# A change to a kernel

A Trainium2 kernel in raw Bass. Each change is traced through the code before it is run; then its result is given, and at the end why.

## The inputs

From the reference program:

~~~python
kernel_name = 'mk_adaln_d2_jaxref_r8_86e89a'
~~~

The reference program's inputs, by name, type and shape:

~~~text
L0_attn_x: float32 [4, 512, 256]
L0_attn_lora_start_indices: int32 [4]
L0_attn_Wq: float32 [256, 256]
L0_attn_Aq: float32 [4, 16, 256]
L0_attn_Bq: float32 [4, 256, 16]
L0_attn_Wk: float32 [256, 256]
L0_attn_Ak: float32 [4, 16, 256]
L0_attn_Bk: float32 [4, 256, 16]
L0_attn_Wv: float32 [256, 256]
L0_attn_Av: float32 [4, 16, 256]
L0_attn_Bv: float32 [4, 256, 16]
L0_attn_Wo: float32 [256, 256]
L0_attn_Ao: float32 [4, 16, 256]
L0_attn_Bo: float32 [4, 256, 16]
L0_ffn_gate_w: float32 [16, 256]
L0_ffn_w_gate: float32 [16, 176, 256]
L0_ffn_w_up: float32 [16, 176, 256]
L0_ffn_w_down: float32 [16, 256, 176]
L0_c: float32 [4, 256]
L0_wmod: float32 [256, 1536]
L1_attn_mask: int32 [2, 1, 256]
L1_attn_in_proj_w: float32 [8512, 256]
L1_attn_conv_w: float32 [4352, 1, 4]
L1_attn_conv_b: float32 [4352]
L1_attn_A_log: float32 [64]
L1_attn_dt_bias: float32 [64]
L1_attn_D: float32 [64]
L1_attn_norm_w: float32 [4096]
L1_attn_out_proj_w: float32 [256, 4096]
L1_ffn_gate_w: float32 [256, 32]
L1_ffn_wg: float32 [32, 256, 96]
L1_ffn_wu: float32 [32, 256, 96]
L1_ffn_wd: float32 [32, 96, 256]
L1_ffn_sg: float32 [256, 192]
L1_ffn_su: float32 [256, 192]
L1_ffn_sd: float32 [192, 256]
L1_c: float32 [4, 256]
L1_wmod: float32 [256, 1536]
~~~

## The kernel

This version passes the check below. Parts that the changes do not touch are left out, as marked.

~~~python
from contextlib import ExitStack
import numpy as np
import concourse.bass as bass
from concourse import mybir
FP32 = mybir.dt.float32
F32R = mybir.dt.float32r
BF16 = mybir.dt.bfloat16
I32 = mybir.dt.int32
U32 = mybir.dt.uint32
ALU = mybir.AluOpType
ACT = mybir.ActivationFunctionType
AX = mybir.AxisListType
P = 128
D = 256
KD = D // P
GROUPS = 4
SEQ = 512
TT = SEQ // P
HEADS, DK = 16, 16
SLOT = 64
RANK, LORAS = 16, 4
EPS = 1e-5
NEG = -3.0e38
SSM_HEADS, SSM_P, SSM_N = 64, 64, 128
INNER = SSM_HEADS * SSM_P
FT = INNER // P
TAPS = 4
E0, TOP0, I0 = 16, 2, 176
E1, TOP1, I1, SHARED = 32, 6, 96, 192
NT = GROUPS * TT
TOKENS = GROUPS * SEQ
ROW = D + 2
Q0 = (TOKENS * TOP0 + E0 * (P - 1)) // P
Q1 = (TOKENS * TOP1 + E1 * (P - 1)) // P
SPREAD = 3
class Tally:
    def __init__(self, sem, base=0):
        self.sem, self.n, self.turn, self.each = sem, base, None, 0
    def add(self, ins):
        self.n += 1
        ins.then_inc(self.sem, 1)
    def now(self):
        return self.n if self.turn is None else self.turn * self.each + self.n
    def enter(self, turn, each):
        self.turn, self.each, self.first = turn, each, self.n
    def leave(self, turns):
        assert self.n - self.first == self.each, (self.n - self.first, self.each)
        self.turn, self.n = None, self.first + turns * self.each
def build(nc, io, order=("attn", "moe0", "ssm", "moe1")):
    ctx = ExitStack()
    with ctx:
        program(nc, io, ctx, order)
def program(nc, io, ctx, order):
    def sb(name, shape, dt=FP32, where=ctx):
        return where.enter_context(nc.sbuf_tensor(name, shape, dt))
    sems = {}
    def sem(name):
        if name not in sems:
            sems[name] = ctx.enter_context(nc.semaphore(name))
        return sems[name]
    bank = [ctx.enter_context(nc.psum_tensor(f"bank{i}", [P, 512], FP32)) for i in range(8)]
# ... lines 62 to 67 left out
    zero_r = sb("zero_r", [P, 512], BF16)
    ones_c = sb("ones_c", [P, 1])
    iota_e = sb("iota_e", [P, E1])
    stats = sb("stats", [P, GROUPS * TT, 6])
    mv = sb("mv", [P, GROUPS * TT, 2])
    rs = sb("rs", [P, 4, GROUPS * TT])
    xn = sb("xn", [P, TT, D])
    h32 = sb("h32", [P, KD, SEQ])
# ... lines 76 to 86 left out
    xs = [nc.dram_tensor(f"sorted_rows{l}", (q * P, ROW), FP32).ap() for l, q in enumerate((Q0, Q1))]
    wi_split = nc.dram_tensor("in_weights_split", (FT, P, 2, 2 * D), FP32).ap()
    wo_kept = nc.dram_tensor("out_weights_normed", (FT, P, D), FP32).ap()
    sums_kept = nc.dram_tensor("running_sums", (GROUPS * FT, 2 * SEQ), FP32).ap()
    sums = [[nc.dram_tensor(f"expert_sums{l}_{a}", (TOKENS + P, D), FP32).ap() for a in range(SPREAD)]
# ... lines 92 to 99 left out
        def __init__(self, e, name, chain):
            self.e, self.name, self.meet = e, name, Tally(met)
            self.own = Tally(chain) if chain is not None else None
            self.calls = {stage: Tally(None) for stage in ("norm",)}
            self.passes, self.waited = sem("waits_passed_" + name), False
        def together(self):
            if self.waited:
                self.passed()
            self.e.drain().then_inc(met, 1)
            self.meet.n += 4
            self.e.wait_ge(met, self.meet.now())
            self.passed()
        def passed(self):
            self.e.sem_inc(self.passes, 1)
            self.waited = False
        def step(self, ins):
            self.own.add(ins)
            self.e.wait_ge(self.own.sem, self.own.now())
            self.waited = True
        def call(self, stage):
            self.calls[stage].n += 1
            return self.calls[stage].now()
        def enter(self, turn, meets, steps, calls):
            self.meet.enter(turn, 4 * meets)
            for stage, tally in self.calls.items():
                tally.enter(turn, calls[stage])
            if self.own is not None:
                self.own.enter(turn, steps)
        def leave(self, turns):
            self.meet.leave(turns)
            for tally in self.calls.values():
                tally.leave(turns)
            if self.own is not None:
                self.own.leave(turns)
# ... lines 134 to 136 left out
    def norm_dve(v, b, layer, meanwhile=None, last=None):
# ... lines 138 to 145 left out
        v.e.wait_ge(s_dve, v.own.now())
        v.e.tensor_scalar(rs[:, 0, 0:TT], mv[:, 0:TT, 1], EPS, None, ALU.add).then_inc(n_var, 1)
        v.e.wait_ge(n_root, c)
        rsqrt_dve(v, TT)
        for i in range(TT):
            v.e.tensor_scalar(xn[:, i, :], x[:, bass.ds(b * TT + i, 1), :], mv[:, i, 0:1],
                              rs[:, 2, i:i + 1], ALU.subtract, ALU.mult).then_inc(n_rows, 1)
        if meanwhile:
            meanwhile()
# ... lines 155 to 167 left out
    def modulation(b, layer, half, k):
        return (mod_t[:, layer, 3 * half + 1, k, bass.ds(b, 1)], mod_t[:, layer, 3 * half + 0, k, bass.ds(b, 1)])
    def rsqrt_dve(v, n):
        v.step(v.e.reciprocal(rs[:, 2, 0:n], rs[:, 1, 0:n]))
        v.step(v.e.tensor_tensor(rs[:, 3, 0:n], rs[:, 0, 0:n], rs[:, 2, 0:n], ALU.mult))
        v.step(v.e.tensor_tensor(rs[:, 3, 0:n], rs[:, 3, 0:n], rs[:, 2, 0:n], ALU.mult))
        v.step(v.e.tensor_scalar(rs[:, 3, 0:n], rs[:, 3, 0:n], -0.5, 1.5, ALU.mult, ALU.add))
        v.step(v.e.tensor_tensor(rs[:, 2, 0:n], rs[:, 2, 0:n], rs[:, 3, 0:n], ALU.mult))
    def norm_act(a, b, layer, last=None):
        c = a.call("norm")
        hb_hi = mixer_rows[layer][0]
        a.e.wait_ge(n_var, c)
        a.e.activation(rs[:, 1, 0:TT], rs[:, 0, 0:TT], ACT.Sqrt).then_inc(n_root, 1)
        a.e.wait_ge(n_turned, c)
        for k in range(KD):
# ... lines 183 to 190 left out
    def norm_pe(t):
        c = t.call("norm")
        for i in range(TT):
            t.e.wait_ge(n_rows, c * TT + (i + 1 - TT))
            for k in range(KD):
                mm = t.e.transpose(bank[k][:, i * P:(i + 1) * P], xn[:, i, k * P:(k + 1) * P], ident[:, :])
        mm.then_inc(n_turned, 1)
        t.together()
    def norm_pool(g):
        g.call("norm")
        g.together()
    NORM_MEETS, NORM_STEPS = 1, TT * 2 + 5 + KD
    def token_major(banks, i):
        return banks[i // 2][:, (i % 2) * D:(i % 2 + 1) * D]
# ... lines 205 to 218 left out
    TAIL_MEETS, TAIL_STEPS = 1, 2 * TT
    ONE_GROUP = {"norm": 1}
# ... lines 221 to 244 left out
    FEATURES = [0, 1, 3, 4]
    FEATURE_BANK = [bank[0], bank[7]]
    GATE_BANKS = [(bank[1], bank[2]), (bank[3], bank[4]), (bank[5], bank[6]), (bank[1], bank[2])]
    MOD_UNITS = [("features", 0), ("gate", 0), ("gate", 1), ("features", 1), ("gate", 2), ("gate", 3)]
    def setup_sync(e):
        small = [(ct[:, :, :, :], io["ct"]), (gwf[:, :, :], io["gw"]), (ident[:, :], io["ident"]),
                 (ident_b[:, :], io["ident_b"]), (iota_e[:, :], io["iota_e"]), (tri_b[:, :], io["tri_b"]),
                 (iota_q[:, :], io["iota_q"]), (steps[:, :], io["steps"]), (tok[:, :], io["tok"]),
                 (blank[:, :], io["blank"])]
        assert SETUP_IN == 16 * len(small)
        for dst, src in small:
            e.dma_start(dst, src).then_inc(s_in, 16)
        for layer in range(2):
            e.dma_start(wmod[:, layer, :, :], io[f"wmod{layer}"]).then_inc(s_wmod[layer], 16)
        e.dma_start(x[:, :, :], io["x"].rearrange("b (i p) d -> p (b i) d", p=P)).then_inc(s_x_in, 16)
    SETUP_IN = 16 * 10
    SETUP_MEETS = 1
    def setup_dve(v):
        e = v.e
        v.own.add(e.memset(zero_b[:, :], 0.0))
        v.own.add(e.memset(zero_r[:, :], 0.0))
        v.own.add(e.memset(ones_c[:, :], 1.0))
        v.own.add(e.memset(ones_e[:, :], 1.0))
        v.own.add(e.memset(ones_b[:, :], 1.0))
# ... lines 269 to 274 left out
        for k in range(KD):
            e.tensor_copy(csb[:, k, :, :, :],
                          cs[:, k, :, :].unsqueeze(3).broadcast_to([P, 2, GROUPS, P])).then_inc(c_read, 1)
        for unit, (what, n) in enumerate(MOD_UNITS):
            if what == "features":
# ... lines 280 to 310 left out
    def setup_pool(g):
        g.together()
# ... lines 313 to 337 left out
    QKV = 3 * D
# ... lines 339 to 368 left out
    PER_GROUP, WKEPT = FT // GROUPS, 3
    s_atn = sem("attention_in")
    s_blank = [sem(f"scratch_blank{l}") for l in range(2)]
    BLANK = 16 * (1 + SPREAD)
    ATN_IN = 16 * 8
# ... lines 374 to 376 left out
    PROJ = (0, 6)
# ... lines 378 to 380 left out
    QOFF = [0, 128, 384, 768]
    UNITS = [[(3, 0)], [(0, 0), (2, 128)], [(1, 0)]]
    TUNITS = [[(0, 0)], [(1, 0), (3, 384)], [(2, 0)]]
    KOFF = {0: 0, 1: 512, 3: 896, 2: 1024}
    TOFF = [(0, 512), (512, 512), (1024, 256)]
    def attn_sync(e, over):
        loads = [(wt[:, :, :], io["wt"]), (la[:, :, :], io["la"]), (lb[:, :, :], io["lb"]),
                 (starts_i[:, :], io["starts"].rearrange("(o n) -> o n", o=1).broadcast_to([LORAS * RANK, LORAS])),
                 (own_id[:, :], io["own_id"]), (bnum[:, :, :], io["bnum"]), (trig[:, :, :, :], io["trig"]),
                 (mask_a[:, :], io["mask_a"])]
# ... lines 391 to 395 left out
        def blank_rows(layer, q):
            e.dma_start(xs[layer].rearrange("(q p) c -> p q c", p=P),
                        blank[:, :].unsqueeze(1).broadcast_to([P, q, ROW])).then_inc(s_blank[layer], 16)
        def blank_sums(layer):
            for a in range(SPREAD):
                e.dma_start(sums[layer][a].rearrange("(r p) d -> p r d", p=P),
                            blank[:, 0:D].unsqueeze(1).broadcast_to([P, NT + 1, D])).then_inc(s_blank[layer], 16)
        def load(f):
            u = f % 2
            if f >= 2:
                e.wait_ge(s_wlo, f - 1)
            e.dma_start(w_raw[:, u, 0:2 * D], io["wi"][f, :, :]).then_inc(s_wraw[u], 16)
            e.dma_start(w_raw[:, u, 2 * D:3 * D], io["wo"][f, :, :]).then_inc(s_wraw[u], 16)
# ... lines 409 to 424 left out
    def attn_dve(v):
# ... lines 426 to 429 left out
        v.step(e.tensor_tensor(cnt[:, :, :], bnum[:, :, :],
                               starts[:, :].unsqueeze(1).broadcast_to([LORAS * RANK, GROUPS, LORAS]), ALU.is_ge))
        v.step(e.tensor_reduce(pick[:, :], cnt[:, :, :], AX.X, ALU.add))
        v.step(e.tensor_scalar(pick[:, :], pick[:, :], -1.0, 0.0, ALU.add, ALU.max))
# ... lines 434 to 436 left out
        with e.Fori(0, GROUPS) as b:
# ... lines 438 to 440 left out
            def effective():
                e.wait_ge(w_ba, b + 1)
                for k in range(KD):
                    for n in range(2):
                        last = e.tensor_tensor(we[:, k, n * 512:(n + 1) * 512], bank[2 + 2 * k + n][:, :],
                                               wt[:, k, n * 512:(n + 1) * 512], ALU.add)
                last.then_inc(w_sum, 1)
            def effective_low():
                e.wait_ge(w_high, b + 1)
                v.own.add(e.tensor_tensor(we_lo[:, :, :], we[:, :, :], we_hi[:, :, :].bitcast(FP32), ALU.subtract))
            norm_dve(v, b, 0, effective, effective_low)
            for i in range(TT):
                g = b * TT + i
                qk = bank[PROJ[i % 2]][:, :].rearrange("p (h f two) -> p h f two", f=DK // 2, two=2)
                cos = trig[:, 0, i, :].unsqueeze(1).broadcast_to([P, 2 * HEADS, DK // 2])
                sin = trig[:, 1, i, :].unsqueeze(1).broadcast_to([P, 2 * HEADS, DK // 2])
                e.wait_ge(s_qkv, g + 1)
                e.wait_ge(s_dve, v.own.now())
# ... lines 459 to 490 left out
            for i in range(TT):
                src = bank[i][:, :].rearrange("p (h s) -> p h s", s=32)[:, :, 0:DK]
                v.own.add(e.tensor_tensor(on[:, i, :].rearrange("p (h s) -> p h s", s=DK), src,
                                          rsum[:, :, i:i + 1].broadcast_to([P, HEADS, DK]), ALU.mult))
            v.together()
            v.together()
# ... lines 497 to 504 left out
    def attn_evac(e, b, h, who):
        for u in ((0, 2), (1,))[who]:
            n = 3 * h + u
            e.wait_ge(s_turn, b * (3 * HEADS) + n + 1)
            if h >= 2:
                e.wait_ge(s_pv, b * HEADS + h - 1)
            off, size = TOFF[u]
            src, dst = bank[3 + u][:, 0:size], pt[:, h % 2, off:off + size]
            if who == 0:
                e.tensor_copy(dst, src).then_inc(s_ptev, 1)
            else:
                e.activation(dst, src, ACT.Copy).then_inc(sem("probs_out_act"), 1)
    ATTN_MEETS = NORM_MEETS + 1 + 2 + 2 + 1 + TAIL_MEETS
    ATTN_STEPS = (NORM_STEPS + 1 + 1 + TT * (2 + 1 + 3) + 1 + TT + KD
                  + TAIL_STEPS)
    def attn_act(a):
        e = a.e
        hb_hi, hb_lo = mixer_rows[0]
        with e.Fori(0, GROUPS) as b:
            a.enter(b, ATTN_MEETS, 0, ONE_GROUP)
            def effective_high():
                e.wait_ge(w_sum, b + 1)
                e.activation(we_hi[:, :, :], we[:, :, :], ACT.Copy).then_inc(w_high, 1)
            norm_act(a, b, 0, effective_high)
            def values(i):
                e.wait_ge(s_qkv, b * TT + i + 1)
                e.activation(vv[:, i, :, 0:DK], bank[PROJ[i % 2] + 1][:, 0:D].rearrange("p (h s) -> p h s", s=DK),
                             ACT.Copy).then_inc(s_vout, 1)
# ... lines 533 to 545 left out
            for h in range(HEADS):
                if h >= 2:
                    e.wait_ge(s_turn, b * (3 * HEADS) + 3 * (h - 1))
                for u, unit in enumerate(UNITS):
                    e.wait_ge(s_max, b * (3 * HEADS) + 3 * h + u + 1)
                    for q, col in unit:
                        w = P * (q + 1)
                        last = e.activation(pp[:, h % 2, QOFF[q]:QOFF[q] + w], bank[u][:, col:col + w], ACT.Exp,
                                            bias=nmax[:, h, q:q + 1], accum_out=ssum[:, h, q:q + 1])
                    last.then_inc(s_exp, 1)
# ... lines 556 to 570 left out
    def attn_out(e, b, g):
        e.wait_ge(s_pv, b * HEADS + 4 * g + 4)
        e.activation(ot[:, g, :], bank[6 + g % 2][:, :], ACT.Copy).then_inc(s_otev, 1)
# ... lines 574 to 701 left out
        def __init__(self, name, total):
            self.sem, self.base = sem(name), reached.get(name, 0)
            reached[name] = self.base + total
        def __call__(self, n):
            return self.sem, self.base + n
    def signal(name, total):
        return Signal(name, total)
    def experts(layer):
        name = f"experts{layer}"
        NE, TOP, F, Q = ((E0, TOP0, I0, Q0), (E1, TOP1, I1, Q1))[layer]
        SH = (0, NT)[layer]
        UNITS_ALL = SH + Q
        FW = (I0, SHARED)[layer]
        CD = (2, 1)[layer]
        FP = (P, I1)[layer]
        LOADED, TURNED, YIELDED, HALF = 8, 3, 5, NT // 2
# ... lines 718 to 747 left out
        WLOADS = 4
        LOADS = 2 * WLOADS + (2 if SH else 0)
        steps_of = ["LOGITS"] + ["SHIFTED"] * (layer == 0) + [
            "PROBS", "MASK", "RANK", "OWNER_COLUMN", "OWNER_ROW", "OWNER"]
        after = {what: n + 1 for n, what in enumerate(steps_of)}
# ... lines 753 to 765 left out
        B_T, B_G, B_A, B_Y = (bank[0], bank[1]), (bank[2], bank[3]), (bank[4], bank[5]), (bank[6], bank[7])
        def added(e, q):
            e.wait_ge(*s_add[q % SPREAD](16 * (q // SPREAD + 1)))
# ... lines 769 to 789 left out
        def pe(t):
            e = t.e
            def turn(b):
                e.wait_ge(*s_rows(b + 1))
                if b >= 2:
                    e.wait_ge(*s_ht(KD * (b - 1)))
                for i in range(TT):
                    for k in range(KD):
                        mm = e.transpose(bank[4 + 2 * (b % 2) + k][:, i * P:(i + 1) * P],
                                         xn_of[b % 2][:, i, k * P:(k + 1) * P], ident[:, :])
                mm.then_inc(s_turned.sem, 1)
# ... lines 801 to 823 left out
            for i in range(NT - 1):
                e.matmul(bank[3][:, (i + 1) * NE:n].rearrange("p (i e) -> p i e", e=NE), ones_b[:, :],
                         mask[:, i:i + 1, :].broadcast_to([P, NT - 1 - i, NE]), start=False, stop=(i == NT - 2),
                         skip_group_check=True)
            for i in range(NT):
# ... lines 829 to 836 left out
            def turn_tile(n):
                q = n - SH
                e.wait_ge(*s_xt[q % LOADED](16 * (q // LOADED + 1)))
                if q >= 2:
                    e.wait_ge(*s_xT(q - 1))
                for k in range(KD):
                    mm = e.transpose(B_T[q % 2][:, k * P:(k + 1) * P], xt[:, q % LOADED, k * P:(k + 1) * P],
                                     ident[:, :])
                mm.then_inc(s_t.sem, 1)
# ... lines 846 to 860 left out
            def turn_hidden(n):
                e.wait_ge(*s_act(n + 1))
                if n >= 2:
                    e.wait_ge(*s_aT(n - 1))
                if n < SH or CD == 2:
                    f = SHARED if n < SH else F
                    e.transpose(B_A[n % 2][:, 0:P], act_t[:, n % 2, 0:P], ident[:, :])
                    mm = e.transpose(B_A[n % 2][:, P:2 * P], act_t[:, n % 2, f - P:f], ident[:, :])
                else:
                    mm = e.transpose(B_A[n % 2][0:F, 0:P], act_t[:, n % 2, 0:F], ident[:, :])
                mm.then_inc(s_at.sem, 1)
# ... lines 872 to 897 left out
        def act(a):
            e = a.e
            e.wait_ge(*s_var(1))
            e.activation(rs[:, 1, :], rs[:, 0, :], ACT.Sqrt).then_inc(s_root.sem, 1)
            for b in range(GROUPS):
                e.wait_ge(*s_turned(b + 1))
# ... lines 904 to 907 left out
            if layer == 0:
                e.wait_ge(*s_route(after["SHIFTED"]))
                e.activation(pr, pr, ACT.Exp).then_inc(s_route.sem, 1)
            else:
                e.wait_ge(*s_route(after["LOGITS"]))
                e.activation(pr, flat_rows(bank[2][:, 0:NT * NE]), ACT.Exp, scale=-1.0).then_inc(s_route.sem, 1)
            for pair in range(NT // 2):
                e.wait_ge(*s_back(pair + 1))
                e.activation(rows[:, 2 * pair:2 * pair + 2, 0:D],
                             bank[pair % 2][:, :].rearrange("p (i d) -> p i d", i=2), ACT.Copy).then_inc(s_rowed.sem, 1)
            def turned_out(n):
                q = n - SH
                e.wait_ge(*s_t(q + 1))
                if q >= TURNED:
                    e.wait_ge(*s_gu(n - TURNED + 1))
                e.activation(xT[:, q % TURNED, :, :], B_T[q % 2][:, 0:D].rearrange("p (k t) -> p k t", k=KD),
                             ACT.Copy).then_inc(s_xT.sem, 1)
            def tanh(n):
                f = SHARED if n < SH else F
                e.wait_ge(*s_gu(n + 1))
                if n >= 2:
                    e.wait_ge(*s_sg(n - 1))
                e.activation(th[:, n % 2, 0:f], B_G[n % 2][:, 0:f], ACT.Tanh, scale=0.5).then_inc(s_th.sem, 1)
            def yielded(n):
                q = n - SH
                e.wait_ge(*s_y(n + 1))
                if q >= YIELDED:
                    added(e, q - YIELDED)
                e.activation(yo[:, q % YIELDED, :], B_Y[n % 2][:, 0:D], ACT.Identity,
                             scale=xt[:, q % LOADED, D:D + 1]).then_inc(s_yo.sem, 1)
# ... lines 938 to 970 left out
        def dve(v):
# ... lines 972 to 978 left out
            e.wait_ge(s_dve, v.own.now())
            e.tensor_scalar(rs[:, 0, :], mv[:, :, 1], EPS, None, ALU.add).then_inc(s_var.sem, 1)
            e.wait_ge(*s_root(1))
            rsqrt_dve(v, NT)
            for b in range(GROUPS):
                if b >= 2:
                    e.wait_ge(*s_turned(b - 1))
                for i in range(b * TT, (b + 1) * TT):
                    last = e.tensor_scalar(xn_of[b % 2][:, i - b * TT, :], x[:, i, :], mv[:, i, 0:1],
                                           rs[:, 2, i:i + 1], ALU.subtract, ALU.mult)
                last.then_inc(s_rows.sem, 1)
            def every(col):
                return col.unsqueeze(2).broadcast_to([P, NT, NE])
            if layer == 0:
                logits = flat_rows(bank[2][:, 0:NT * NE])
# ... lines 994 to 1012 left out
            v.step(e.tensor_copy(top_f[:, :, :], top_i[:, :, :]))
            everyone = iota_e[:, 0:NE].unsqueeze(1).broadcast_to([P, NT, NE])
            for j in range(TOP):
                v.own.add(e.tensor_tensor(eqs[:, j, :, :], everyone,
                                          top_f[:, :, j:j + 1].broadcast_to([P, NT, NE]), ALU.is_equal))
            e.wait_ge(s_dve, v.own.now())
            for j in range(1, TOP):
# ... lines 1020 to 1027 left out
            v.step(e.tensor_scalar(wsum[:, 1, :], wsum[:, 1, :], 0.5, None, ALU.mult))
            e.tensor_tensor(tw[:, :, :], top[:, :, :], wsum[:, 1, :].unsqueeze(2).broadcast_to([P, NT, 8]),
                            ALU.mult).then_inc(s_tw.sem, 1)
            e.wait_ge(*s_route(after["RANK"]))
            v.step(e.tensor_tensor(over_steps, bank[4][:, 0:NE].unsqueeze(2).broadcast_to([P, NE, NT]),
                                   steps[:, :].unsqueeze(1).broadcast_to([P, NE, NT]), ALU.is_gt))
            v.step(e.tensor_reduce(ntile[:, 0:NE], over_steps, AX.X, ALU.add))
            v.step(e.tensor_tensor_scan(ended[:, 0:NE], ones_e[:, 0:NE], ntile[:, 0:NE], 0.0, ALU.mult, ALU.add))
            v.step(e.tensor_tensor(began[:, 0:NE], ended[:, 0:NE], ntile[:, 0:NE], ALU.subtract))
            v.step(e.scalar_tensor_tensor(out=place, in0=began[:, 0:NE].unsqueeze(1).broadcast_to([P, NT, NE]),
                                          scalar=float(P), in1=flat_rows(bank[3][:, 0:NT * NE]), op0=ALU.mult,
                                          op1=ALU.add))
# ... lines 1040 to 1049 left out
            def hidden(n):
                f = SHARED if n < SH else F
                e.wait_ge(*s_th(n + 1))
                e.scalar_tensor_tensor(out=sg[:, n % 2, 0:f], in0=th[:, n % 2, 0:f], scalar=1.0,
                                       in1=B_G[n % 2][:, 0:f], op0=ALU.add, op1=ALU.mult).then_inc(s_sg.sem, 1)
                e.wait_ge(*s_sg(n + 1))
                if n >= 2:
                    e.wait_ge(*s_at(n - 1))
                e.tensor_tensor(act_t[:, n % 2, 0:f], sg[:, n % 2, 0:f], B_G[n % 2][:, f:2 * f],
                                ALU.mult).then_inc(s_act.sem, 1)
            def turned_out(n):
                e.wait_ge(*s_at(n + 1))
                if n >= 2:
                    e.wait_ge(*s_y(n - 1))
                if n < SH or CD == 2:
                    e.tensor_copy(aT[:, n % 2, :, :].rearrange("p c t -> p (c t)"),
                                  B_A[n % 2][:, 0:2 * P]).then_inc(s_aT.sem, 1)
                else:
                    e.tensor_copy(aT[0:F, n % 2, 0, :], B_A[n % 2][0:F, 0:P]).then_inc(s_aT.sem, 1)
            def shared(n):
                e.wait_ge(*s_y(n + 1))
                tmp = picked_rows[:, n % 2, :]
                v.step(e.scalar_tensor_tensor(out=tmp, in0=B_Y[n % 2][:, 0:D], scalar=0.5,
                                              in1=gates[:, gate, n // TT, :], op0=ALU.mult, op1=ALU.mult))
                e.tensor_tensor(x[:, n, :], x[:, n, :], tmp, ALU.add).then_inc(s_sh.sem, 1)
            for s in range(-2, UNITS_ALL + 1):
                if 0 <= s + 1 < UNITS_ALL:
                    hidden(s + 1)
                if 0 <= s < UNITS_ALL:
                    turned_out(s)
                if 0 <= s - 1 < SH:
                    shared(s - 1)
            if SH:
                e.wait_ge(*s_sh(SH))
            for b in range(GROUPS):
                e.wait_ge(*s_got[b](16 * SPREAD))
                total = got[:, b, 0, :, :]
                for a in range(1, SPREAD):
                    v.step(e.tensor_tensor(total, total, got[:, b, a, :, :], ALU.add))
                v.step(e.tensor_tensor(total, total, gates[:, gate, b:b + 1, :].broadcast_to([P, TT, D]), ALU.mult))
                rows_b = x[:, b * TT:(b + 1) * TT, :]
                last = e.tensor_tensor(rows_b, rows_b, total, ALU.add)
                if layer == 1:
                    last.then_inc(s_final, 1)
            v.together()
        picked_rows = xn[:, 0:2, :]
        return (sync, act, pool, dve, pe), 4
    first_experts = experts(0)
    cw = sb("cw", [P, FT + 2, TAPS + 1])
    dsk = sb("dsk", [P, FT])
    a_neg = sb("a_neg", [P, 2])
    dtb = sb("dtb", [P, 2])
    mix, start, stream = ExitStack(), ExitStack(), ExitStack()
    NC, NB, U, BACK = TT, GROUPS * FT, 4, 4
    h_hi = sb("h_hi", [P, KD, TOKENS], F32R, where=mix)
    h_lo = sb("h_lo", [P, KD, TOKENS], F32R, where=mix)
    g_mat = sb("g_mat", [P, GROUPS, NC, P], where=mix)
    b_tok = sb("b_tok", [P, GROUPS, NC - 1, P], where=mix)
    c_t = sb("c_t", [P, GROUPS, NC - 1, P], where=mix)
    cum_tok = sb("cum_tok", [P, NC, 2, NB], where=mix)
    dt_tok = sb("dt_tok", [P, NC, 2, NB], where=mix)
    dec_tok = sb("dec_tok", [P, NC - 1, 2, NB], where=mix)
    e_tok = sb("e_tok", [P, NC - 1, 2, NB], where=mix)
    e_in = sb("e_in", [P, 2, NB, NC - 1], where=mix)
    wi = sb("wi", [P, U, 2, 2 * D], where=mix)
    wo = sb("wo", [P, 2, D], where=mix)
    wb = sb("wb", [P, 4, D], where=start)
    wb_hi = sb("wb_hi", [P, 4, D], F32R, where=start)
    wb_lo = sb("wb_lo", [P, 4, D], F32R, where=start)
    last_f = sb("last_f", [P, P], where=start)
    last_r = sb("last_r", [P, P], F32R, where=start)
    reset = sb("reset", [P, SEQ], where=start)
    dt_u = sb("dt_u", [P, 2, 2, SEQ], where=start)
    dt_v = sb("dt_v", [P, 2, 2, SEQ], where=start)
    dt_t = sb("dt_t", [P, 2, 2, SEQ], where=start)
    bc = sb("bc", [P, 2, 2, SEQ], where=start)
    th_bc = sb("th_bc", [P, 2, SEQ], where=start)
    ct_hi = sb("ct_hi", [P, NC, SSM_HEADS], F32R, where=start)
    ct_lo = sb("ct_lo", [P, NC, SSM_HEADS], F32R, where=start)
    keep = sb("keep", [P, SEQ], BF16, where=start)
    start.close()
    cv = sb("cv", [P, 2, SEQ], where=stream)
    thx, thg = sb("thx", [P, SEQ], where=stream), sb("thg", [P, SEQ], where=stream)
    xc = sb("xc", [P, U, SEQ], where=stream)
    sgt = sb("sgt", [P, U, SEQ], where=stream)
    l_mat = sb("l_mat", [P, U, 2, SEQ], where=stream)
    xdt = sb("xdt", [P, U, NC, P], where=stream)
    xdec = sb("xdec", [P, NC - 1, P], where=stream)
    st = sb("st", [P, 2, NC - 1, P], where=stream)
    y_off = sb("y_off", [P, NC - 1, P], where=stream)
    yd = sb("yd", [P, SEQ], where=stream)
    yg = sb("yg", [P, 2, SEQ], where=stream)
    sq = sb("sq", [P, SEQ], where=stream)
    m_mat = outs[:, :, :].rearrange("p (s h) t -> p s h t", s=2)
    total = gates[:, 0, :, :]
    sq_sum = gates[:, 1, :, :].rearrange("p (s a) d -> p s (a d)", s=2)
    stream.close()
    mix.close()
    s_ssm = sem("mixer_in")
    s_wi = [sem(f"in_weights_in{u}") for u in range(U)]
    s_wo = [sem(f"out_weights_in{u}") for u in range(2)]
    s_lb = [sem(f"running_in{u}") for u in range(U)]
    SSM_IN = 16 * 8
    SSM_MEETS = 2
    h32_of = (h32, outs[:, 2:4, :])
    p_var, p_root, p_rows, p_turned, p_high = [signal(n, count) for n, count in (
        ("variance", 1), ("root", 1), ("rows", GROUPS), ("turned", GROUPS), ("modulated", KD * GROUPS))]
    (p_full, p_low, g_wb, g_proj, g_dt, g_bias, g_abs, g_log, g_taps,
     g_tanh, g_cum, g_bc, g_turned, g_bc_out, g_ct, g_last, g_last_used, g_dec, g_out, g_masked) = [
        sem("mixer_" + n) for n in (
            "full", "low", "start_weights", "projected",
            "dt_in", "bc_bias", "minus_abs", "log", "bc_taps", "bc_tanh", "running_sums", "bc",
            "sums_turned", "bc_products", "sums_split", "last_sums", "last_sums_used", "decays", "start_out", "products_masked")]
    def mixer_rows_pe(e, b):
        e.wait_ge(*p_rows(b + 1))
        if b >= 2:
            e.wait_ge(p_full, KD * (b - 1))
            e.wait_ge(*p_high(KD * (b - 1)))
        for i in range(TT):
            for k in range(KD):
                mm = e.transpose(bank[4 + 2 * (b % 2) + k][:, i * P:(i + 1) * P],
                                 xn_of[b % 2][:, i, k * P:(k + 1) * P], ident[:, :])
        mm.then_inc(p_turned.sem, 1)
    def start_pe(e):
        def project(b):
            e.wait_ge(p_low, KD * (b + 1))
            if b == 0:
                e.wait_ge(g_wb, 3)
            for n, w in enumerate((2, 3, 0, 1)):
                if b and n == 0:
                    e.wait_ge(g_dt, 2 * b)
                if b and n == 2:
                    e.wait_ge(g_taps, b)
                m = 0
                for k in range(KD):
                    for l, r in ((wb_hi, h_hi), (wb_hi, h_lo), (wb_lo, h_hi)):
                        mm = e.matmul(bank[n][:, :], l[:, w, k * P:(k + 1) * P], r[:, k, b * SEQ:(b + 1) * SEQ],
                                      start=(m == 0), stop=(m == 3 * KD - 1))
                        m += 1
                mm.then_inc(g_proj, 1)
        def turn_sums(b):
            s = b % 2
            e.wait_ge(g_cum, b + 1)
            if b:
                e.wait_ge(g_out, 3 * b)
                e.wait_ge(g_ct, b)
                e.wait_ge(g_last_used, b)
            for c in range(NC):
                cols = slice(c * P, (c + 1) * P)
                for hh in range(2):
                    hc = slice((c * 2 + hh) * FT, (c * 2 + hh + 1) * FT)
                    e.transpose(bank[5][:, hc], dt_v[0:FT, s, hh, cols], ident[0:FT, 0:FT])
                    mm = e.transpose(bank[4][:, hc], dt_t[0:FT, s, hh, cols], ident[0:FT, 0:FT])
            mm.then_inc(g_turned, 1)
        def products(b):
            s = b % 2
            e.wait_ge(g_bc, b + 1)
            if b:
                e.wait_ge(g_out, 3 * b)
                e.wait_ge(g_masked, b)
            for c in range(NC):
                cols = slice(c * P, (c + 1) * P)
                e.matmul(bank[7][:, cols], bc[:, s, 0, cols], bc[:, s, 1, cols], start=True, stop=True)
            for c in range(NC - 1):
# ... lines 1214 to 1216 left out
        def last_sums(b):
            e.wait_ge(g_ct, b + 1)
            e.wait_ge(g_out, 3 * b + 1)
            n = NC * SSM_HEADS
            e.matmul(bank[4][:, n:2 * n], last_r[:, :], ct_hi[:, :, :].rearrange("p c h -> p (c h)"), start=True,
                     stop=False)
            e.matmul(bank[4][:, n:2 * n], last_r[:, :], ct_lo[:, :, :].rearrange("p c h -> p (c h)"), start=False,
                     stop=True).then_inc(g_last, 1)
# ... lines 1225 to 1240 left out
    def start_act(e):
        e.wait_ge(s_ssm, SSM_IN)
        e.activation(wb_hi[:, :, :], wb[:, :, :], ACT.Copy).then_inc(g_wb, 1)
        e.activation(a_neg[:, :], a_neg[:, :], ACT.Exp).then_inc(g_wb, 1)
        e.wait_ge(*p_var(1))
        e.activation(rs[:, 1, :], rs[:, 0, :], ACT.Sqrt).then_inc(p_root.sem, 1)
        def high(b):
            e.wait_ge(*p_turned(b + 1))
            for k in range(KD):
                scale, shift = modulation(b, 1, 0, k)
                if k == 1:
                    e.wait_ge(p_full, KD * b + 1)
                e.activation(h_hi[:, k, b * SEQ:(b + 1) * SEQ], bank[4 + 2 * (b % 2) + k][:, :], ACT.Identity,
                             bias=shift, scale=scale).then_inc(p_high.sem, 1)
# ... lines 1255 to 1268 left out
        def softplus(b):
            s = b % 2
            e.wait_ge(g_abs, 2 * b + 1)
            e.activation(dt_v[:, s, :, :], dt_v[:, s, :, :], ACT.Exp).then_inc(g_abs, 1)
            e.wait_ge(g_abs, 2 * b + 2)
            e.activation(dt_v[:, s, :, :], dt_v[:, s, :, :], ACT.Ln, bias=1.0).then_inc(g_log, 1)
        def tanh(b):
            e.wait_ge(g_taps, b + 1)
            if b:
                e.wait_ge(g_bc, b)
            for n in range(2):
                e.activation(th_bc[:, n, :], bc[:, b % 2, n, :], ACT.Tanh, scale=0.5).then_inc(g_tanh, 1)
        def tables(b):
# ... lines 1282 to 1291 left out
            e.activation(e_in[:, :, heads, 1:NC - 1],
                         bank[4][:, n:2 * n].rearrange("p (c h f) -> p h f c", c=NC, h=2)[:, :, :, 1:NC - 1],
                         ACT.Exp).then_inc(g_last_used, 1)
            e.activation(e_tok[:, :, :, heads],
                         cum_tok[:, 1:NC, :, heads], ACT.Exp)
            e.activation(dec_tok[:, :, :, heads], dec_tok[:, :, :, heads], ACT.Exp)
        high(0)
        high(1)
# ... lines 1300 to 1311 left out
    def start_dve(v):
# ... lines 1313 to 1320 left out
        e.wait_ge(s_dve, v.own.now())
        e.tensor_scalar(rs[:, 0, :], mv[:, :, 1], EPS, None, ALU.add).then_inc(p_var.sem, 1)
        e.wait_ge(g_wb, 2)
        e.tensor_tensor(wb_lo[:, :, :], wb[:, :, :], wb_hi[:, :, :].bitcast(FP32), ALU.subtract).then_inc(g_wb, 1)
# ... lines 1325 to 1329 left out
        def rows(b):
            if b >= 2:
                e.wait_ge(*p_turned(b - 1))
            for i in range(b * TT, (b + 1) * TT):
                last = e.tensor_scalar(xn_of[b % 2][:, i - b * TT, :], x[:, i, :], mv[:, i, 0:1],
                                       rs[:, 2, i:i + 1], ALU.subtract, ALU.mult)
            last.then_inc(p_rows.sem, 1)
        def full(b):
            e.wait_ge(*p_turned(b + 1))
            if b >= 2:
                e.wait_ge(p_low, KD * (b - 1))
            for k in (1, 0):
                if k == 0:
                    e.wait_ge(*p_high(KD * b + 1))
                scale, shift = modulation(b, 1, 0, k)
                e.tensor_scalar(h32_of[b % 2][:, k, :], bank[4 + 2 * (b % 2) + k][:, :], scale, shift, ALU.mult,
                                ALU.add).then_inc(p_full, 1)
        def minus_abs(b):
            s = b % 2
            e.wait_ge(g_dt, 2 * (b + 1))
            e.scalar_tensor_tensor(out=dt_v[:, s, :, :], in0=dt_u[:, s, :, :], scalar=-1.0, in1=dt_u[:, s, :, :],
                                   op0=ALU.mult, op1=ALU.min).then_inc(g_abs, 1)
# ... lines 1352 to 1364 left out
        def sums(b):
            s = b % 2
            e.wait_ge(g_log, b + 1)
            v.step(e.scalar_tensor_tensor(out=dt_t[:, s, :, :], in0=dt_u[:, s, :, :], scalar=0.0,
                                          in1=dt_v[:, s, :, :], op0=ALU.max, op1=ALU.add))
            for hh in range(2):
                v.own.add(e.tensor_scalar(dt_u[:, s, hh, :], dt_t[:, s, hh, :], a_neg[:, hh:hh + 1], None, ALU.mult))
            e.wait_ge(s_dve, v.own.now())
            for hh in range(2):
                last = e.tensor_tensor_scan(dt_v[:, s, hh, :], reset[:, :], dt_u[:, s, hh, :], 0.0, ALU.mult, ALU.add)
            last.then_inc(g_cum, 1)
        def silu(b):
            e.wait_ge(g_tanh, 2 * (b + 1))
            for w in range(2):
                last = e.scalar_tensor_tensor(out=bc[:, b % 2, w, :], in0=th_bc[:, w, :], scalar=1.0,
                                              in1=bc[:, b % 2, w, :], op0=ALU.add, op1=ALU.mult)
            last.then_inc(g_bc, 1)
# ... lines 1382 to 1394 left out
        def decays(b):
            s, n, heads = b % 2, NC * SSM_HEADS, slice(b * FT, (b + 1) * FT)
            e.wait_ge(g_last, b + 1)
            e.tensor_tensor(dec_tok[:, :, :, heads],
                            bank[4][:, n:2 * n].rearrange("p (c h f) -> p c h f", c=NC, h=2)[:, 0:NC - 1, :, :],
                            cum_tok[:, 0:NC - 1, :, heads],
                            ALU.subtract).then_inc(g_dec, 1)
# ... lines 1402 to 1421 left out
    def start_pool(e):
        for b in range(GROUPS):
            for k in range(KD):
                cols = slice(b * SEQ, (b + 1) * SEQ)
                e.wait_ge(p_full, KD * (b + 1))
                e.wait_ge(*p_high(KD * b + k + 1))
                e.tensor_tensor(h_lo[:, k, cols], h32_of[b % 2][:, k, :], h_hi[:, k, cols].bitcast(FP32),
                                ALU.subtract).then_inc(p_low, 1)
# ... lines 1430 to 1436 left out
    PSZ, PSX, PO, PT, PY = bank[2], (bank[3], bank[4]), bank[5], bank[6], bank[7]
    def done(g, each=1):
        return each * g + (each + BACK)
# ... lines 1440 to 1454 left out
        def run(b, it, u):
            step(en, [Tile(b, it, u, back) for back in range(BACK + 1)])
# ... lines 1457 to 1467 left out
    def mixer_sync(e, over):
# ... lines 1469 to 1476 left out
        def weights(f, slot):
            e.dma_start(wi[:, slot, :, :], wi_split[f, :, :, :]
                        .rearrange("o p a n -> p (o a) n")).then_inc(s_wi[slot], 16)
# ... lines 1480 to 1488 left out
        def step(_, tiles):
            w = tiles[0]
            if w.live:
# ... lines 1492 to 1495 left out
                e.dma_start(l_mat[:, w.four, :, :].rearrange("p h t -> p (h t)"),
                            sums_kept[bass.ds(w.g, 1), :].broadcast_to([P, 2 * SEQ])).then_inc(s_lb[w.four], 16)
            w = tiles[4]
            if w.live:
# ... lines 1500 to 1505 left out
        def project(w, dst, base, sem_done):
            n = 0
            for k in range(KD):
                cols = slice(base + k * P, base + (k + 1) * P)
                tok = slice(w.b * SEQ, (w.b + 1) * SEQ)
                hi, lo = [wi[:, w.four, part, cols].bitcast(F32R) for part in range(2)]
                for l, r in ((hi, h_hi), (hi, h_lo), (lo, h_hi)):
                    mm = e.matmul(dst[:, :], l, r[:, k, tok], start=(n == 0), stop=(n == 3 * KD - 1))
                    n += 1
            mm.then_inc(sem_done, 1)
# ... lines 1516 to 1564 left out
            for i in range(TT):
                mm = e.matmul(token_major((bank[0], bank[1]), i), yg[:, w.two, i * P:(i + 1) * P], wo[:, w.two, :],
                              start=False, stop=w.end, skip_group_check=True)
            mm.then_inc(s_o, 1)
    def mixer_pe_between(t, b):
        e = t.e
        e.wait_ge(s_evac, 2 * (b + 1))
        e.wait_ge(s_acc, done(b * FT + FT - 1))
        for i in range(TT):
            mm = e.matmul(bank[0][:, i:i + 1], sq_sum[:, b % 2, i * P:(i + 1) * P], ones_c[:, :], start=True, stop=True)
        mm.then_inc(s_ones, 1)
        if b + 1 < GROUPS:
            e.wait_ge(t_var, b + 1)
            for o in range(KD):
                e.matmul(bank[o][:, :], zero_b[:, :], zero_r[:, :], start=True, stop=False, skip_group_check=True)
    def mixer_act_step(a, tiles):
        e = a.e
        w = tiles[3]
        if w.live:
            e.wait_ge(s_off, done(w.g))
            e.wait_ge(s_y, done(w.g - 1))
            for c in range(NC - 1):
                for hh in range(2):
                    rows = slice(hh * SSM_P, (hh + 1) * SSM_P)
                    last = e.activation(y_off[:, c, rows], PO[:, c * P + hh * SSM_P:c * P + (hh + 1) * SSM_P],
                                        ACT.Identity, scale=e_tok[:, c, hh, bass.ds(w.g, 1)])
            last.then_inc(s_offs, 1)
        w = tiles[1]
        if w.live:
            e.wait_ge(s_lb[w.four], 16 + w.loaded_i)
            for hh in range(2):
                for c in range(NC):
                    part = l_mat[:, w.four, hh, c * P:(c + 1) * P]
                    last = e.activation(part, part, ACT.Relu, bias=cum_tok[:, c, hh, bass.ds(w.g, 1)], scale=-1.0)
            last.then_inc(s_diff, 1)
        w = tiles[0]
        if w.live:
            e.wait_ge(s_x, done(w.g))
            e.wait_ge(s_xc, done(w.g - 2))
            e.activation(cv[:, w.two, :], PSX[w.two][:, :], ACT.Identity, bias=cw[:, bass.ds(w.f, 1), TAPS],
                         scale=cw[:, bass.ds(w.f, 1), TAPS - 1]).then_inc(s_cv, 1)
        w = tiles[1]
        if w.live:
            e.wait_ge(s_diff, done(w.g))
            e.activation(l_mat[:, w.four, :, :], l_mat[:, w.four, :, :], ACT.Exp, scale=-1.0).then_inc(s_l, 1)
        w = tiles[4]
        if w.live:
            e.wait_ge(s_yg, done(w.g))
            e.wait_ge(s_acc, done(w.g - 1))
            e.activation(sq[:, :], yg[:, w.two, :], ACT.Square).then_inc(s_sq, 1)
        w = tiles[0]
        if w.live:
            e.wait_ge(s_tap, done(w.g, 3))
            e.wait_ge(s_xc, done(w.g - 1))
            e.activation(thx[:, :], cv[:, w.two, :], ACT.Tanh, scale=0.5).then_inc(s_thx, 1)
        w = tiles[0]
        if w.live:
            e.wait_ge(s_z, done(w.g))
            e.wait_ge(s_sg, done(w.g - 1))
            e.activation(thg[:, :], PSZ[:, :], ACT.Tanh, scale=0.5).then_inc(s_thz, 1)
    def mixer_act_between(a, b):
        e = a.e
        e.wait_ge(s_o, done(b * FT + FT - 1))
        if b:
            e.wait_ge(s_tailed, b)
        for o in range(KD):
            e.activation(total[:, 2 * o:2 * o + 2, :], bank[o][:, :].rearrange("p (i d) -> p i d", i=2),
                         ACT.Copy).then_inc(s_evac, 1)
        e.wait_ge(t_var, b + 1)
        e.activation(rs[:, 1, 0:TT], rs[:, 0, 0:TT], ACT.Sqrt).then_inc(t_root, 1)
    def mixer_dve_step(v, tiles):
        e = v.e
        w = tiles[2]
        if w.live:
            e.wait_ge(s_ss, done(w.g))
            e.wait_ge(s_off, done(w.g - 2))
            e.tensor_copy(st[:, w.two, 0, :], PT[:, 0:P]).then_inc(s_st, 1)
            for c in (1, 2):
                e.wait_ge(s_st, done(w.g, 3) + (c - 3))
                for hh in range(2):
                    cols = slice(hh * SSM_P, (hh + 1) * SSM_P)
                    last = e.scalar_tensor_tensor(out=st[:, w.two, c, cols], in0=st[:, w.two, c - 1, cols],
                                                  scalar=e_in[:, hh, bass.ds(w.g, 1), c],
                                                  in1=PT[:, c * P + hh * SSM_P:c * P + (hh + 1) * SSM_P],
                                                  op0=ALU.mult, op1=ALU.add)
                last.then_inc(s_st, 1)
        w = tiles[2]
        if w.live:
            mult_decay(v, w)
        w = tiles[1]
        if w.live:
            e.wait_ge(s_t, done(w.g))
            e.wait_ge(s_y, done(w.g - U))
            e.tensor_tensor(xdt[:, w.four, :, :].rearrange("p c (h f) -> p c h f", h=2),
                            PT[:, :].rearrange("p (c h f) -> p c h f", c=NC, h=2),
                            dt_tok[:, :, :, bass.ds(w.g, 1)].broadcast_to([P, NC, 2, SSM_P]),
                            ALU.mult).then_inc(s_xdt, 1)
        w = tiles[0]
        if w.live:
            e.wait_ge(s_cv, done(w.g))
            for n in range(1, TAPS):
                if n > 1:
                    e.wait_ge(s_tap, done(w.g, 3) + (n - 1 - 3))
                e.scalar_tensor_tensor(out=cv[:, w.two, n:SEQ], in0=PSX[w.two][:, 0:SEQ - n],
                                       scalar=cw[:, bass.ds(w.f, 1), TAPS - 1 - n], in1=cv[:, w.two, n:SEQ],
                                       op0=ALU.mult, op1=ALU.add).then_inc(s_tap, 1)
        w = tiles[3]
        if w.live:
            e.wait_ge(s_y, done(w.g))
            e.wait_ge(s_yg, done(w.g - 1))
            e.scalar_tensor_tensor(out=yd[:, :], in0=xc[:, w.four, :], scalar=dsk[:, bass.ds(w.f, 1)], in1=PY[:, :],
                                   op0=ALU.mult, op1=ALU.add).then_inc(s_yd, 1)
        w = tiles[0]
        if w.live:
            e.wait_ge(s_thx, done(w.g))
            e.wait_ge(s_yd, done(w.g - U))
            e.scalar_tensor_tensor(out=xc[:, w.four, :], in0=thx[:, :], scalar=1.0, in1=cv[:, w.two, :],
                                   op0=ALU.add, op1=ALU.mult).then_inc(s_xc, 1)
        w = tiles[0]
        if w.live:
            e.wait_ge(s_thz, done(w.g))
            e.wait_ge(s_yg, done(w.g - U))
            e.scalar_tensor_tensor(out=sgt[:, w.four, :], in0=thg[:, :], scalar=1.0, in1=PSZ[:, :],
                                   op0=ALU.add, op1=ALU.mult).then_inc(s_sg, 1)
    def mult_decay(v, w):
        v.e.wait_ge(s_l, done(w.g))
        v.e.wait_ge(s_y, done(w.g - 2))
        v.e.tensor_tensor(m_mat[:, w.two, :, :], l_mat[:, w.four, :, :],
                          g_mat[:, w.b, :, :].rearrange("p c l -> p (c l)").unsqueeze(1).broadcast_to([P, 2, SEQ]),
                          ALU.mult).then_inc(s_m, 1)
    def mixer_dve_between(v, b):
        e = v.e
        e.wait_ge(s_ones, b + 1)
        e.tensor_scalar(rs[:, 0, 0:TT], bank[0][:, 0:TT], 1.0 / (4 * INNER), EPS, ALU.mult,
                        ALU.add).then_inc(t_var, 1)
        e.wait_ge(t_root, b + 1)
        rsqrt_dve(v, TT)
        v.step(e.tensor_scalar(rnorm[:, :], rs[:, 2, 0:TT], 0.5, None, ALU.mult))
        e.wait_ge(s_evac, 2 * (b + 1))
        for i in range(TT):
            v.own.add(e.scalar_tensor_tensor(out=total[:, i, :], in0=total[:, i, :], scalar=rnorm[:, i:i + 1],
# ... lines 1706 to 1710 left out
    def mixer_pool_step(q, tiles):
        e = q.e
        w = tiles[1]
        if w.live:
            e.wait_ge(s_xdt, done(w.g))
            e.wait_ge(s_ss, done(w.g - 1))
            e.tensor_tensor(xdec[:, :, :].rearrange("p c (h f) -> p c h f", h=2),
                            xdt[:, w.four, 0:NC - 1, :].rearrange("p c (h f) -> p c h f", h=2),
                            dec_tok[:, :, :, bass.ds(w.g, 1)].broadcast_to([P, NC - 1, 2, SSM_P]),
                            ALU.mult).then_inc(s_xdec, 1)
        w = tiles[4]
# ... lines 1722 to 1732 left out
    def mixer_pool_between(q, b):
        e = q.e
        if b + 1 < GROUPS:
            if b:
                e.wait_ge(s_ones, b)
            e.memset(sq_sum[:, (b + 1) % 2, :], 0.0).then_inc(s_zeroed, 1)
            e.wait_ge(s_zeroed, b + 2)
    def mixer_pe(t):
        for s in (s_x, s_z, s_t, s_ss, s_off, s_y, s_o):
            t.e.drain().then_inc(s, BACK)
        start_pe(t.e)
        t.together()
        mixer_stream(t, mixer_pe_step, mixer_pe_between)
        t.together()
    def mixer_act(a):
        for s in (s_cv, s_thx, s_thz, s_diff, s_l, s_sq, s_offs):
            a.e.drain().then_inc(s, BACK)
        start_act(a.e)
        a.together()
        mixer_stream(a, mixer_act_step, mixer_act_between)
        a.together()
    def mixer_dve(v):
        for s in (s_tap, s_xc, s_sg, s_m, s_xdt, s_st, s_yd):
            v.e.drain().then_inc(s, BACK)
        start_dve(v)
        v.together()
        v.e.drain().then_inc(g_masked, 1)
        mixer_stream(v, mixer_dve_step, mixer_dve_between)
        v.together()
    def mixer_pool(q):
        for s in (s_xdec, s_yg, s_acc):
            q.e.drain().then_inc(s, BACK)
        start_pool(q.e)
        q.e.memset(sq_sum[:, 0, :], 0.0).then_inc(s_zeroed, 1)
        q.together()
        mixer_stream(q, mixer_pool_step, mixer_pool_between)
        q.together()
# ... lines 1770 to 1776 left out
    def _(sync):
        setup_sync(sync)
        for name in order:
            stages[name][0][0](sync, begins[name])
        for b in range(GROUPS):
            sync.wait_ge(s_final, b + 1)
            sync.dma_start(io["out"][b].rearrange("(i p) d -> p i d", p=P),
                           x[:, b * TT:(b + 1) * TT, :]).then_inc(s_out, 16)
        sync.wait_ge(s_out, 16 * GROUPS)
    @block.scalar
    def _(scalar):
        a = Engine(scalar, "act", s_act)
        setup_act(a)
        for name in order:
            stages[name][0][1](a)
    @block.gpsimd
    def _(pool):
        g = Engine(pool, "pool", None)
        setup_pool(g)
        for name in order:
            stages[name][0][2](g)
    @block.vector
    def _(vector):
        v = Engine(vector, "dve", s_dve)
        setup_dve(v)
        for name in order:
            stages[name][0][3](v)
    @block.tensor
    def _(pe):
        t = Engine(pe, "pe", None)
        setup_pe(t)
        for name in order:
            stages[name][0][4](t)
def bf16_bits(table):
    return (table.astype(np.float32).view(np.uint32) >> 16).astype(np.uint16)
def layout(i):
# ... lines 1813 to 1819 left out
    o["ident_b"] = bf16_bits(np.eye(P))
    o["iota_e"] = np.broadcast_to(np.arange(E1, dtype=np.float32), (P, E1))
    part = np.arange(P)
    o["tri_b"] = bf16_bits((part[:, None] < part[None, :]) * 1.0)
    o["iota_q"] = part.astype(np.float32).reshape(P, 1)
    o["steps"] = np.broadcast_to(np.arange(NT, dtype=np.float32) * P, (P, NT))
    o["tok"] = (np.arange(NT)[None, :] * P + part[:, None]).astype(np.int32)
    blank = np.zeros((P, ROW), np.float32)
# ... lines 1828 to 1834 left out
    o["own_id"] = np.repeat(np.arange(LORAS, dtype=np.float32), RANK).reshape(-1, 1)
    o["bnum"] = np.broadcast_to(np.arange(GROUPS, dtype=np.float32)[None, :, None], (LORAS * RANK, GROUPS, LORAS))
    inv = (np.float32(10000.0) ** (-np.arange(0, DK, 2, dtype=np.float32) / np.float32(DK))).astype(np.float32)
    ang = (np.arange(SEQ, dtype=np.float32)[:, None] * inv[None, :]).astype(np.float32)
# ... lines 1839 to 1847 left out
    by_parity = lambda a: np.tile(a.reshape(FT, 2, *a.shape[1:]), (4, 1) + (1,) * (a.ndim - 1))
# ... lines 1849 to 1855 left out
    o["wb"] = np.stack([*rows(win[2 * INNER:2 * INNER + 2 * SSM_N]), *rows(by_parity(dt_rows).transpose(1, 0, 2).reshape(2 * P, D))],
                       axis=1)
    o["last_f"] = np.broadcast_to((row == P - 1).astype(f32)[:, None], (P, P))
    o["reset"] = np.broadcast_to((np.arange(SEQ) % P != 0).astype(f32), (P, SEQ))
    o["keep"] = bf16_bits(np.tile(np.where(row[None, :] < row[:, None], 0.0, 0.25), (1, TT)))
    cat = np.concatenate
    def gate_up(g, u):
        return cat([g, u], axis=-1).reshape(*g.shape[:-2], KD, P, -1)
    def down(w):
        f = w.shape[-2]
        second = w[..., f - P:, :].copy()
        second[..., 0:2 * P - f, :] = 0.0
        return np.stack([w[..., 0:P, :], second], axis=-3)
# ... lines 1869 to 1876 left out
def kernel(**inputs):
# ... lines 1878 to 1881 left out
    io = {k: nc.dram_tensor("in_" + k, a.shape, mybir.dt.from_np(a.dtype), kind="ExternalInput").ap()
          for k, a in arrays.items()}
    out = (GROUPS, SEQ, D)
    io["out"] = nc.dram_tensor("out_x", out, FP32, kind="ExternalOutput").ap()
# ... lines 1886 to 1892 left out
~~~

## The check

Each version is built for the chip and then run in the instruction-level simulator with its race detector on. The run must end, and the outputs must be finite and agree with the reference within bounds. A version can fail by a data race, a semaphore race, a deadlock, NaN or inf, wrong values, a read of memory that it has not written, or a refusal by the build. The simulator fills memory that was never written with NaN and refuses most reads of bytes that still belong to an earlier tile.

## Change 1, to the kernel above

~~~diff
--- before.py
+++ after.py
@@ -1140,6 +1140,7 @@
     yd = sb("yd", [P, SEQ], where=stream)
     yg = sb("yg", [P, 2, SEQ], where=stream)
     sq = sb("sq", [P, SEQ], where=stream)
+    warm = sb("warm", [P, 1], where=stream)
     m_mat = outs[:, :, :].rearrange("p (s h) t -> p s h t", s=2)
     total = gates[:, 0, :, :]
     sq_sum = gates[:, 1, :, :].rearrange("p (s a) d -> p s (a d)", s=2)
@@ -1632,6 +1633,7 @@
                          ACT.Copy).then_inc(s_evac, 1)
         e.wait_ge(t_var, b + 1)
         e.activation(rs[:, 1, 0:TT], rs[:, 0, 0:TT], ACT.Sqrt).then_inc(t_root, 1)
+        e.activation(warm[:, :], ones_c[:, :], ACT.Exp)
     def mixer_dve_step(v, tiles):
         e = v.e
         w = tiles[2]
~~~

### Trace

1. Hunk 1 adds `warm = sb("warm", [P, 1], where=stream)` after `sq`: an FP32 SBUF tensor, 4 data bytes per partition, last on the `stream` stack. Hunk 2 appends `e.activation(warm[:, :], ones_c[:, :], ACT.Exp)` to `mixer_act_between`, after the Sqrt that increments `t_root`. It reads `ones_c`, writes `warm`, and touches no semaphore and no PSUM bank.

2. Space. Mixer tensors in bytes per partition: `h_hi` 16384, `h_lo` 16384, `g_mat` 8192, `b_tok` 6144, `c_t` 6144, `cum_tok` 4096, `dt_tok` 4096, `dec_tok`, `e_tok`, `e_in` 3072 each, `wi` 16384, `wo` 2048, in all 89088. Stream: `cv` 4096, `thx` and `thg` 4096, `xc` 8192, `sgt` 8192, `l_mat` 16384, `xdt` 8192, `xdec` 1536, `st` 3072, `y_off` 1536, `yd` 2048, `yg` 4096, `sq` 2048, in all 63488. The `start` set totals 55296, so the stream set is the larger one and `warm` may raise the peak. The two printed sets give 152576, against about 212992 usable by the Trainium skill's SBUF page. The `ctx` tensors are partly left out, so the total cannot be formed. Growth is 4 bytes plus any padding, which leaves a small residual risk.

3. Does `warm` share bytes with something live? It is entered after `sq` and before `stream.close()`, so it overlaps neither `mix` nor any other stream tensor. It may overlap, after `mix.close()`, tensors of a later stage. At the front, `mixer_act` runs `start_act(a.e)`, then `a.together()`, then `mixer_stream(...)`. `together` issues `self.e.drain().then_inc(met, 1)` and waits until `met` has grown by 4. PE, DVE and Pool do likewise after their start functions, so their start work has ended.

4. At the back, trip b = 3 issues the last write to `warm`, with no increment of its own. `mixer_act` calls `a.together()` after `mixer_stream`. The Trainium skill's PSUM page says a drain waits for the engine to go fully idle, so the increment on `met` covers the write. The other engines wait for that count before moe1 starts. The missing increment matters to nobody else, since no other line reads or writes `warm`.

5. Is `ones_c` written before the read? `v.own.add(e.memset(ones_c[:, :], 1.0))` in `setup_dve` writes all 128 partitions in FP32, long before. The setup DVE ending is left out, but the printed Pool side calls `g.together()`, and `together` waits for four arrivals. The mixer also has its own meeting in step 3: DVE drains there, which covers the memset by itself. `ones_c` lives in `ctx`, so it is never freed. No printed line rewrites it; the PE reads it as the moving operand in `mixer_pe_between`, and these two reads of SBUF, by PE and ScalarE, do not conflict.

6. Do the four writes to `warm` race with each other? Between b = 0 and b = 1 the engine runs `mixer_act_step` for a group of FT = 32 tiles. Each live step issues Relu on `l_mat`, `last.then_inc(s_diff, 1)`, and later `e.wait_ge(s_diff, done(w.g))`. With BACK = 4, tile g waits for g + 5. That increment belongs to an activation issued after the earlier `warm` write, and ScalarE is a strict FIFO, as the skill's tensor-engine page says. The same holds from b = 1 to 2 and from 2 to 3. How `mixer_stream` nests its loops is left out, but any group's steps carry this wait.

7. Neighbours on ScalarE. The preceding Sqrt writes `rs[:, 1, 0:TT]` and signals `t_root`; the Exp touches neither `rs` nor `total`. DVE waits `e.wait_ge(t_root, b + 1)`, and its value is met by the Sqrt alone. No Tally counts this instruction, and `a.leave` asserts only over counted ones.

8. Legality and table. ScalarE reads and writes SBUF; both operands are FP32 `[P, 1]` on the same partitions. Exp(1) is 2.718, finite. Could the table left by Exp spoil a later Copy, Tanh or Sqrt? The skill's ScalarE page says the compiler back end puts a load before every activation that needs one, so the table state does not alter values.

9. Weighing. The value is dead, the source is constant and ready, and no semaphore count moves. The riskiest new access is the last unsignalled write to `warm`, whose bytes a later stage may reuse; the drain in `a.together()` after `mixer_stream` closes it. What remains is the unseen SBUF total and the unseen loop. The forecast is a pass.

Verdict before the run: it passes the check (chance of passing: 93 in 100).

### Result

The version passed the check. It also gave the right result on a Trainium2 chip.

## Why change 1 passed

A near version failed with a data race:

~~~text
RaceCondition: Single-core race (core 0)
WRITE(rs) without proper synchronization with prior op WRITE(rs) which is Activation instruction #1332, but this WRITE is only synchronized with Activation instructions through #1331.
Prior Instruction I-2994 : ACT Activation out=[dt.float32@rs_set+48:[[64, 128], [1, 4]]] in=[dt.float32@ones_c_set:[[1, 128], [0, 4]], 0, 1, 0] func=ActivationFunctionType.Exp 
Current Instruction I-10376 : DVE TensorTensor wait:S[dve_chain]>=437 out=[dt.float32@rs_set+48:[[64, 128], [1, 4]]] in=[dt.float32@rs_set:[[64, 128], [1, 4]], dt.float32@rs_set+32:[[64, 128], [1, 4]]] op=AluOpType.mult  update:S[dve_chain]++1
~~~

From that version to this one:

~~~diff
--- before.py
+++ after.py
@@ -1141,4 +1141,5 @@
     yg = sb("yg", [P, 2, SEQ], where=stream)
     sq = sb("sq", [P, SEQ], where=stream)
+    warm = sb("warm", [P, 1], where=stream)
     m_mat = outs[:, :, :].rearrange("p (s h) t -> p s h t", s=2)
     total = gates[:, 0, :, :]
@@ -1633,5 +1634,5 @@
         e.wait_ge(t_var, b + 1)
         e.activation(rs[:, 1, 0:TT], rs[:, 0, 0:TT], ACT.Sqrt).then_inc(t_root, 1)
-        e.activation(rs[:, 3, 0:TT], ones_c[:, 0:1].broadcast_to([P, TT]), ACT.Exp)
+        e.activation(warm[:, :], ones_c[:, :], ACT.Exp)
     def mixer_dve_step(v, tiles):
         e = v.e
~~~

The added Exp is issued after the Sqrt whose `.then_inc(t_root, 1)` releases DVE, so DVE does not wait for the Exp. Its destination therefore decides the case. `warm[:, :]` is an SBUF tensor of its own, and no printed DVE line reads or writes it.

The near version wrote `rs[:, 3, 0:TT]`. After `e.wait_ge(t_root, b + 1)`, DVE runs `rsqrt_dve(v, TT)`, whose second step writes `rs[:, 3, 0:n]`. The message names that pair at `rs_set+48`, which is row 3 of 16 columns: ACT I-2994 (Exp, Activation #1332) and DVE I-10376 (TensorTensor mult, waiting `dve_chain` >= 437). DVE was synchronized only through #1331, likely the Sqrt that increments `t_root`.

The rule comes from the message and the code: an increment on one activation does not cover the next one. `rsqrt_dve` is unchanged and stands in the passing kernel too, where no ACT write goes to row 3 after the `t_root` increment.

The source `ones_c` is filled in `setup_dve` and ordered by later meetings. Reuse of `warm`'s bytes by a later stage is ordered by the drain in `a.together()` after `mixer_stream`. Between groups, ACT's own `e.wait_ge(s_diff, done(w.g))` follows a later increment on the same engine.

The trace in hindsight. The forecast was right. Step 7 decided it: the Exp touches neither `rs` nor `total`, and DVE's `t_root` wait is met by the Sqrt alone. Steps 3, 4 and 6 closed the front, the back and the repeated writes. The sizes recount to 89088, 63488 and 55296 bytes, with 152576 for the two sets. Step 2 left the full SBUF total open, and the build settles that it fits. Step 6 rested on the unseen loop of `mixer_stream`; the run shows no race reported there. Step 8 took the table loads from the skill's ScalarE page, and the correct chip result agrees with it.

To carry over. When a dummy activation is added after the instruction that signals another engine, check that its destination is not touched by what that signal releases, because the signal does not cover it; then find the drain or wait that orders any later reuse of those bytes.
